# A change to a kernel

A Trainium2 kernel in raw Bass. Each change is traced through the code before it is run; then its result is given, and at the end why.

## The inputs

The reference program's inputs, by name, type and shape:

~~~text
x: float32 [128, 32, 256]
ctx_1024: float32 [128, 257, 256]
L0_xattn_wq: float32 [256, 256]
L0_xattn_wk: float32 [256, 256]
L0_xattn_wv: float32 [256, 256]
L0_attn_W_in: float32 [1024, 256]
L0_attn_b_in: float32 [1024]
L0_attn_W_gate: float32 [512, 256]
L0_attn_b_gate: float32 [512]
L0_attn_W_out: float32 [256, 512]
L0_attn_b_out: float32 [256]
L0_attn_A_log: float32 [512, 16]
L0_attn_B_mat: float32 [512, 16]
L0_attn_C_mat: float32 [512, 16]
L0_attn_D_vec: float32 [512]
L0_ffn_W_fc: float32 [1024, 256]
L0_ffn_ln_w: float32 [1024]
L0_ffn_ln_b: float32 [1024]
L0_ffn_W_proj: float32 [256, 1024]
L1_xattn_Wq: float32 [256, 256]
L1_xattn_bq: float32 [256]
L1_xattn_Wk: float32 [256, 256]
L1_xattn_bk: float32 [256]
L1_xattn_Wv: float32 [256, 256]
L1_xattn_bv: float32 [256]
L1_xattn_scale: float32 [1, 1, 256]
L1_attn_W_q: float32 [256, 256]
L1_attn_W_k: float32 [256, 256]
L1_attn_W_v: float32 [256, 256]
L1_attn_W_o: float32 [256, 256]
L1_attn_W_down_kv: float32 [256, 64]
L1_attn_W_up_k: float32 [64, 256]
L1_attn_W_up_v: float32 [64, 256]
L1_ffn_w1: float32 [1024, 256]
L1_ffn_b1: float32 [1024]
L1_ffn_w2: float32 [256, 1024]
L1_ffn_b2: float32 [256]
~~~

## The kernel

This version passes the check below. Parts that the changes do not touch are left out, as marked.

~~~python
from contextlib import ExitStack
import numpy as np
import concourse.bass as bass
from concourse import mybir
F32 = mybir.dt.float32
F32R = mybir.dt.float32r
BF16 = mybir.dt.bfloat16
ALU = mybir.AluOpType
ACT = mybir.ActivationFunctionType
AX_X = mybir.AxisListType.X
ds = bass.ds
P = 128
B = 128
T = 32
# ... lines 15 to 17 left out
GB = P // T
NG = B // GB
SG = 4
NS = NG // SG
SB = SG * GB
TS = SG * P
EI = 512
# ... lines 25 to 36 stand in the diff
HH = 8
HF = 1024
FC = HF // P
LN_EPS = 1e-5
K_EPS = 1e-6
LAG = SG
STEPS = NG + LAG + 1
RING = 6
MAGIC = 12582912.0
class Chain:
    def __init__(self, eng, sem, base=0):
        self.eng, self.sem, self.base, self.n = eng, sem, base, 0
    def __call__(self, ins):
        self.n += 1
        ins.then_inc(self.sem, 1)
        self.eng.wait_ge(self.sem, self.base + self.n)
def apart(eng):
    eng.nop(nofuse=True)
def perceiver(nc, a, out):
# ... lines 56 to 58 left out
    def sb(name, shape, dt=F32):
        return alloc(ctx, name, shape, dt)
    def sem(name):
        return ctx.enter_context(nc.semaphore(name))
    with ctx:
        x_mid = nc.dram_tensor("x_mid", (NG * P, D), F32, kind="Internal").ap()
# ... lines 65 to 73 left out
        ident = sb("ident", [P, P])
# ... lines 75 to 79 left out
        sums, tot, thr, nthr, gam = (sb(n, [P, 4]) for n in "sums tot thr nthr gam".split())
        ones = sb("ones", [P, P])
        nhalf = sb("nhalf", [P, 4])
        roots = sb("roots", [P, 8])
        s_nat = [sem(f"w2_nat{i}") for i in range(4)]
        s_abs, s_sum, s_sign, s_sign_links = (sem(n) for n in "w2_abs w2_sum w2_sign w2_sign_links".split())
# ... lines 86 to 94 left out
def loop1(nc, a, outer, alloc, g):
    stack = ExitStack()
    counted = []
    def sb(name, shape, dt=F32):
        return alloc(stack, name, shape, dt)
    def sem(name):
        s = stack.enter_context(nc.semaphore(name))
        counted.append(s)
        return s
    with stack:
# ... lines 105 to 109 left out
        w_oT = sb("w_oT", [P, CB, D])
        kbias = sb("kbias", [P, 2, D], BF16)
        ones_b = sb("ones_b", [P, P], BF16)
        epi = sb("epi", [P, D])
        bout = sb("bout", [P, D])
        cols = sb("cols", [P, 4 * CB + 2 * CB * NST])
        d_vec, b_x, b_dl, b_gh = (cols[:, k * CB:(k + 1) * CB] for k in range(4))
        a_neg = cols[:, 4 * CB:4 * CB + CB * NST].rearrange("p (c n) -> p c n", c=CB)
        w_st = cols[:, 4 * CB + CB * NST:].rearrange("p (c n) -> p c n", c=CB)
# ... lines 119 to 125 stand in the diff
        s26 = [sb(f"s26_{i}", [P, 8]) for i in range(2)]
        rat = [sb(f"rat{i}", [P, 8]) for i in range(2)]
        rk = [sb(f"rk{i}", [P, 4]) for i in range(2)]
        Gs = sb("Gs", [P, DC, GB, D])
        kvt = sb("kvt", [P, GB, DC, T])
        kse = sb("kse", [P, D])
        xcur = [sb(f"xcur{i}", [P, D]) for i in range(2)]
        xT = sb("xT", [P, DC, TS])
        qT = sb("qT", [P, DC, TS])
        bst = sb("bst", [P, 6])
        mv0, mv1 = sb("mv0", [P, 2]), sb("mv1", [P, 2])
        ve0, ve1 = sb("ve0", [P, 1]), sb("ve1", [P, 1])
        rstd0, rstd1 = sb("rstd0", [P, 1]), sb("rstd1", [P, 1])
        mx, nbias = sb("mx", [P, 1]), sb("nbias", [P, 1])
        negm, rsum, rinv = (sb(n, [P, 1]) for n in "negm rsum rinv".split())
# ... lines 141 to 148 left out
        dx = sb("dx", [P, TS])
        gate = sb("gate", [P, TS])
        abuf = [sb(f"abuf{i}", [P, 2, TS]) for i in range(2)]
        gL = [sb(f"gL{i}", [P, 2, TS]) for i in range(2)]
        gV = [gL[1], sb("gV", [P, 2, TS])]
        gP = [sb(f"gP{i}", [P, 2, TS]) for i in range(3)]
        yac = sb("yac", [P, 2, TS])
        yg = sb("yg", [P, CB, TS])
        v = {**g, **locals()}
        v["sems"] = {n: sem(n) for n in (
            "xb_ready xo_ready x0_bst x0_var x0_rstd x_bst x_var x_rstd nbias_ready lnh_ready hT_full hT_ready q_full q_ready xT_in "
# ... lines 160 to 166 stand in the diff
        prologue1(nc, a, v, sem)
        main1(nc, a, v)
        with nc.Block() as block:
            @block.gpsimd
            def _(pool):
                for s in counted:
# ... lines 173 to 181 stand in the diff
    wqT = yg[:, 2, :].rearrange("p (c n) -> p c n", c=DC)
    wkT = yg[:, 3, :].rearrange("p (c n) -> p c n", c=DC)
    ab, ey, w1, dd = (gP[0][:, k, :].rearrange("p (r n) -> p r n", r=2)[:, r, :] for k in range(2) for r in range(2))
    ln1, t5, t6, bki = (gP[1][:, k, :].rearrange("p (r n) -> p r n", r=2)[:, r, :] for k in range(2) for r in range(2))
    kl, kl2, kl3, vl = (gL[0][:, k, :].rearrange("p (r n) -> p r n", r=2)[:, r, :] for k in range(2) for r in range(2))
    hi_b, mid_b, lo_b = (gL[1][:, 0, :].bitcast(BF16).rearrange("p (r n) -> p r n", r=4)[:, r, :] for r in range(3))
    kl_n, kl_j = (gL[1][:, 1, :].rearrange("p (r n) -> p r n", r=2)[:, r, :] for r in range(2))
    left_T = qT[:, 0, 0:DC * P].rearrange("p (c n) -> p c n", c=DC)
    kst = qT[:, 1, 0:DC * P].rearrange("p (c n) -> p c n", c=DC)
# ... lines 191 to 197 stand in the diff
        def _(sp):
            sp.dma_start(wqT, a["h_wqT"]).then_inc(in_qk, 16)
            sp.dma_start(wkT, a["h_wkT"]).then_inc(in_qk, 16)
            sp.dma_start(yg[:, 0:2, 0:TS].rearrange("p c n -> p (c n)"), a["h_rows"].partition_broadcast(P)).then_inc(in_rows, 16)
            sp.dma_start(w_k[:, :, :], a["L1_xattn_Wk"].rearrange("(c p) n -> p c n", p=P)).then_inc(in_k, 16)
            sp.dma_start(wv1[:, :, :], a["L1_xattn_Wv"].rearrange("(c p) n -> p c n", p=P)).then_inc(in_k, 16)
            sp.dma_start(left_T, a["h_leftT"]).then_inc(in_k, 16)
            sp.dma_start(cols[:, :], a["h_cols"]).then_inc(in_cols, 16)
            sp.dma_start(ident[:, :], a["c_ident"]).then_inc(in_cols, 16)
            sp.dma_start(xT[:, :, :], a["h_xT"][0]).then_inc(S["xT_in"], 16)
            sp.dma_start(xcur[0][:, :], a["x"].rearrange("b t d -> (b t) d")[0:P, :]).then_inc(S["x_in"][0], 16)
            sp.dma_start(cT[0][:, :, :, :].rearrange("p b c l -> p (b c l)"), a["h_ctxT"][0]).then_inc(S["cT_in"][0], 16)
            for b in range(GB):
                sp.dma_start(left_n[0][b * T:(b + 1) * T, :], a["ctx_1024"][b, L - 1, :].partition_broadcast(T)).then_inc(S["left_in"][0], 16)
            sp.dma_start(pairmask[:, :], a["c_pairmask"]).then_inc(in_mask, 16)
            sp.dma_start(wv[:, :, :], a["L0_xattn_wv"].rearrange("(c p) n -> p c n", p=P)).then_inc(in_mask, 16)
            sp.dma_start(cx[0][:, :, :, :].rearrange("p b j d -> p b (j d)"),
                         a["ctx_1024"][0:GB, 0:2 * P, :].rearrange("b (p j) d -> p b (j d)", j=2)).then_inc(S["cx_in"][0], 16)
            sp.dma_start(w_pT[:, :, :], a["h_wpT"]).then_inc(in_w, 16)
            sp.dma_start(w_oT[:, :, :], a["h_woT"]).then_inc(in_w, 16)
            sp.wait_ge(s_act, 7)
            with nc.allow_non_contiguous_dma(reason="the left tokens' values, sixteen at a time"):
                sp.dma_start(vleft.rearrange("h b c d -> b c h d"),
# ... lines 221 to 227 stand in the diff
            pool.memset(roots[:, 4:8], -0.5).then_inc(s_set, 1)
            for i in range(2):
                pool.memset(abuf[i][:, :, :], 0.0)
            pool.wait_ge(s_set, 1)
            pool.wait_ge(s_act, 3)
            pool.tensor_tensor(kl3, kl, kl2, ALU.mult).then_inc(s_pool, 1)
# ... lines 234 to 236 left out
        def _(pe):
# ... lines 238 to 252 left out
            for c in range(DC):
                last = pe.transpose(ps_c2[:, c * P:(c + 1) * P], kl_n[:, c * P:(c + 1) * P], ident[:, :])
# ... lines 255 to 272 left out
        def _(dve):
# ... lines 274 to 301 left out
            for j in range(2):
                link(dve.tensor_scalar(kbias[:, j, :], hi_b, ident[:, 0:1], None, ALU.mult))
                for k, piece in ((1, mid_b), (2, lo_b)):
                    link(dve.scalar_tensor_tensor(out=kbias[:, j, :], in0=piece, scalar=ident[:, k:k + 1], in1=kbias[:, j, :],
# ... lines 306 to 313 left out
            link(dve.tensor_tensor(w_st, w_st, c0.unsqueeze(1).broadcast_to([P, CB, NST]), ALU.mult))
            link(dve.tensor_scalar(w_st, w_st, 0.5, None, ALU.mult))
            link(dve.tensor_scalar(d_vec, d_vec, 0.5, None, ALU.mult))
            dve.tensor_tensor(db_x[:, :], d_vec, b_x, ALU.mult)
            dve.tensor_scalar(b_gh, b_gh, 0.5, None, ALU.mult)
# ... lines 319 to 324 left out
def drain_uses():
    order = [("q", 0), ("q", 1)]
    for G in range(STEPS):
        g, sc, J = G % SG, G // SG, G - LAG
# ... lines 329 to 333 left out
            order += [("q", 2 * (sc + 1)), ("q", 2 * (sc + 1) + 1)]
    table, by_act, by_dve = {}, 0, 0
    for n, use in enumerate(order):
        table[use] = (n + 1, by_act, by_dve)
        by_act += use[0] != "wo"
        by_dve += use[0] in ("x", "wo")
# ... lines 340 to 350 stand in the diff
    ps_u, ps_m, ps_f, ps_y = v["ps_s"], v["ps_m"], v["ps_c2"], v["ps_t"]
    ps_s = ps_f
    x_mid, x_in, ctx_in = v["x_mid"], a["x"].rearrange("b t d -> (b t) d"), a["ctx_1024"]
    S = v["sems"]
    use = drain_uses()
    def filled(kind, k):
        return use[kind, k][0]
    def act_took(kind, k):
        return use[kind, k][1] + 1
    def dve_took(kind, k):
        return use[kind, k][2] + 1
    def stages(G):
        A = G if G < NG else None
        C = G - 1 if 1 <= G <= NG else None
        J = G - LAG if 0 <= G - LAG < NG else None
        Z = G - LAG - 1 if 0 <= G - LAG - 1 < NG else None
        return A, C, J, Z
    def b3(x, n):
        return x.rearrange("p (c n) -> p c n", c=n)
    def load_x(sp, G):
        if G >= 2:
            sp.wait_ge(S["xb_ready"], G - 1)
            sp.wait_ge(S["lnh_ready"], G - 1)
        sp.dma_start(xcur[G % 2][:, :], x_in[G * P:(G + 1) * P, :]).then_inc(S["x_in"][G % 2], 16)
    def load_left(sp, G):
        if G >= 2:
            sp.wait_ge(S["o_ready"], G - 1)
        for b in range(GB):
            sp.dma_start(left_n[G % 2][b * T:(b + 1) * T, :],
                         ctx_in[G * GB + b, L - 1, :].partition_broadcast(T)).then_inc(S["left_in"][G % 2], 16)
    def load_xT(sp, s):
        if s >= 1:
            sp.wait_ge(S["pj_full"], filled("q", 2 * s - 1))
        sp.dma_start(xT[:, :, :], a["h_xT"][s]).then_inc(S["xT_in"], 16)
# ... lines 385 to 393 left out
    def sync_step(sp, G):
        A, C, J, Z = stages(G)
# ... lines 396 to 410 left out
        if g == 0 and sc >= 2:
            s = sc - 2
            for h in range(2):
                sp.wait_ge(S["pj_dve"], dve_took("wo", 2 * s + h))
                sp.dma_start(x_mid[(2 * s + h) * 2 * P:(2 * s + h + 1) * 2 * P, :].rearrange("(g p) d -> p g d", p=P),
                             xb[s % 2][:, 2 * h:2 * h + 2, :]).then_inc(S["x_out"][h], 16)
    def pe_bank(pe, kind, k):
        _, by_act, by_dve = use[kind, k]
        if by_act:
            pe.wait_ge(S["pj_act"], by_act)
        if by_dve:
            pe.wait_ge(S["pj_dve"], by_dve)
    def pe_queries(pe, s, ec):
        pe.wait_ge(S["xT_in"], 16 * (s + 1))
        pe_bank(pe, "q", 2 * s + ec)
        for dc in range(DC):
            last = pe.matmul(ps_p, m_qk[:, dc, ec * P:(ec + 1) * P], xT[:, dc, :], start=(dc == 0), stop=(dc == DC - 1))
        last.then_inc(S["pj_full"], 1)
    def pe_scores(pe, G):
        pe.wait_ge(S["cT_in"][G % 2], 16 * (G // 2 + 1))
        if G % SG == 0:
            pe.wait_ge(S["pj_act"], act_took("q", 2 * (G // SG) + 1))
# ... lines 433 to 436 left out
        for dc in range(DC):
            for b in range(GB):
                t0 = (G % SG * GB + b) * T
                last = pe.matmul(ps_s[b * T:(b + 1) * T, 0:L], qT[:, dc, t0:t0 + T], cT[G % 2][:, b, dc, :],
# ... lines 441 to 453 left out
    def pe_gram(pe, G, b):
# ... lines 455 to 459 left out
        for dc in range(DC):
            for j in range(2):
                last = pe.matmul(ps_g[:, dc * D:(dc + 1) * D], cx[G % 2][:, b, j, dc * P:(dc + 1) * P],
                                 kcube[N % RING][:, j, :], start=(j == 0), stop=(j == 1))
        last.then_inc(S["g_full"], 1)
    def pe_finish(pe, G):
# ... lines 466 to 469 left out
        for half in range(2):
            for dc in range(DC):
                for r in range(4):
                    f0 = half * P + r * T
                    last = pe.matmul(fin[r * T:(r + 1) * T, :, half, :], wv1[:, dc, f0:f0 + T],
                                     Gs[:, dc, :, f0:f0 + T], start=(dc == 0), stop=(dc == DC - 1),
                                     skip_group_check=True)
        last.then_inc(S["fin_full"], 1)
    def pe_key_sums(pe, G):
# ... lines 479 to 484 left out
        for j in range(2):
            for b in range(GB):
                last = pe.matmul(ps_f[b * T:(b + 1) * T, D:2 * D], ones[:, 0:T], kcube[(G * GB + b) % RING][:, j, :],
                                 start=(j == 0), stop=(j == 1), skip_group_check=True)
        last.then_inc(S["kse_full"], 1)
    def pe_sums(pe, G):
        pe.wait_ge(S["kse_ready"], G + 1)
        pe.wait_ge(S["hT_ready"], G + 1)
        if G + 1 < NG:
            pe.wait_ge(S["x_added"], G + 2)
# ... lines 495 to 511 stand in the diff
            pe.wait_ge(v["in_w"], 32)
        if kind == "delta" and cb == 0:
            pe.wait_ge(S["hT_ready"], SG * (s + 1))
        pe_bank(pe, kind, J)
        r = {"delta": 0, "x": 4, "gate": 8}[kind] + cb
        for dc in range(DC):
            last = pe.matmul(ps_p, w_pT[:, dc, r * P:(r + 1) * P], hT[s % 2][:, dc, :], start=(dc == 0), stop=(dc == DC - 1))
        last.then_inc(S["pj_full"], 1)
    def pe_out(pe, s, h):
        if h == 0:
            pe.wait_ge(S["yg_ready"], CB * (s + 1))
        pe_bank(pe, "wo", 2 * s + h)
        for k in range(2):
            t0 = (2 * h + k) * P
            for cb in range(CB):
                last = pe.matmul(ps_p[:, k * D:(k + 1) * D], yg[:, cb, t0:t0 + P], w_oT[:, cb, :], start=(cb == 0), stop=(cb == CB - 1))
        last.then_inc(S["pj_full"], 1)
    def pe_step(pe, G):
        A, C, J, Z = stages(G)
# ... lines 531 to 534 left out
        if C is not None:
            pe.wait_ge(S["lnh_ready"], C + 1)
            if C:
                pe.wait_ge(S["ks_added"], C)
            for dc in range(DC):
                last = pe.transpose(ps_m[:, dc * P:(dc + 1) * P], lnh[:, dc * P:(dc + 1) * P], ident[:, :])
# ... lines 541 to 550 left out
        if A is not None:
# ... lines 552 to 555 left out
            for j in range(2):
                last = pe.transpose(ps_m[:, j * P:(j + 1) * P], pr[:, j * P:(j + 1) * P], ident[:, :])
# ... lines 558 to 561 left out
        if A is not None:
            pe.wait_ge(S["pT_ready"], A + 1)
            if A == 0:
                pe.wait_ge(v["in_mask"], 32)
# ... lines 566 to 571 left out
        if J is not None:
            pe_project(pe, "gate", J)
        if A is not None:
            pe_keys(pe, A, 2)
            pe.wait_ge(S["o_ready"], A + 1)
            for dc in range(DC):
                last = pe.transpose(ps_m[:, dc * P:(dc + 1) * P], o_sb[:, dc * P:(dc + 1) * P], ident[:, :])
# ... lines 579 to 586 stand in the diff
            pe.wait_ge(S["oT_ready"], A + 1)
            for dc in range(DC):
                last = pe.matmul(ps_m[:, D:2 * D], oT[:, dc, :], wv[:, dc, :], start=(dc == 0), stop=(dc == DC - 1))
            last.then_inc(S["o_full"], 1)
        if g == SG - 1 and sc < NS - 1:
            pe_queries(pe, sc + 1, 0)
        if A is not None:
            pe_keys(pe, A, 3)
        if g == 0 and sc >= 2:
            pe_out(pe, sc - 2, 1)
        if A is not None:
            pe_gram(pe, A, 0)
        if C is not None:
# ... lines 600 to 610 stand in the diff
        for i in range(2):
            if q >= 2 or J:
                act.wait_ge(S["scan_done"], NST * J + 2 * q + i - 3)
            act.activation(abuf[q % 2][:, i, :].rearrange("p (b t) -> p b t", t=T)[:, :, 1:T],
                           delta[J % 2][:, :].rearrange("p (b t) -> p b t", t=T)[:, :, 1:T], ACT.Exp,
                           scale=a_neg[:, J % CB, 2 * q + i:2 * q + i + 1]).then_inc(S["decay_ready"], 1)
    def act_weigh(act, J, q):
        t = pool_home(q)
        for i in range(2):
            act.wait_ge(S["scan_done"], NST * J + 2 * q + i + 1)
            last = act.activation(t[:, i, :], t[:, i, :], ACT.Copy, scale=w_st[:, J % CB, 2 * q + i:2 * q + i + 1])
        last.then_inc(S["scaled"], 1)
    def act_square(act, G, b, first):
        N = G * GB + b
        p, k = (2 * G + b // 2) % 2, b % 2
        if first:
# ... lines 627 to 631 left out
            for j in range(2):
                last = act.activation(ksq[:, j, :], kcube[N % RING][:, j, :], ACT.Square, accum_out=s26[p][:, 2 * k + j:2 * k + j + 1])
            last.then_inc(S["s2_ready"], 1)
        else:
# ... lines 636 to 638 left out
            for j in range(2):
                last = act.activation(junk[:, j, :], kcube[N % RING][:, j, :], ACT.Square, accum_out=s26[p][:, 4 + 2 * k + j:5 + 2 * k + j])
            last.then_inc(S["s6_ready"], 1)
    def act_normalise(act, G):
# ... lines 643 to 645 left out
        for i in range(2):
            N = G * GB + i
            t = kcube[N % RING]
            for j in range(2):
                last = act.activation(t[:, j, :], t[:, j, :], ACT.Copy, scale=rk[k % 2][:, 2 * i + j:2 * i + j + 1])
            last.then_inc(S["kn_ready"], 1)
    def act_gram(act, G, b):
# ... lines 653 to 656 left out
        act.activation(Gs[:, :, b, :], b3(ps_g, DC), ACT.Copy).then_inc(S["gs_ready"], 1)
    def act_query(act, s, ec):
        act.wait_ge(S["pj_full"], filled("q", 2 * s + ec))
        if s:
            act.wait_ge(S["s_full"], SG * s)
        act.activation(qT[:, ec, :], ps_p, ACT.Copy).then_inc(S["pj_act"], 1)
    def act_step(act, G):
        A, C, J, Z = stages(G)
# ... lines 665 to 667 left out
        if Z is not None:
            act_decay(act, Z, 7)
# ... lines 670 to 673 left out
        if J is not None:
            act.wait_ge(S["pj_full"], filled("delta", J))
            if J >= 2:
                act.wait_ge(S["decay_ready"], NST * (J - 1))
                act.wait_ge(S["pj_dve"], dve_took("x", J - 2))
            act.activation(delta[J % 2][:, :], ps_p, ACT.Relu, bias=b_dl[:, J % CB:J % CB + 1]).then_inc(S["pj_act"], 1)
        if Z is not None:
            act_weigh(act, Z, 5)
        if C is not None:
            act_gram(act, C, 1)
        if A is not None:
            act.wait_ge(S["negm_ready"], A + 1)
            if A:
                act.wait_ge(S["o_ready"], A)
                act.wait_ge(S["pT_full"], A)
            act.activation(pr[:, :], ps_s[:, 0:L], ACT.Exp, bias=negm[:, 0:1], scale=rstd0[:, 0:1],
                           accum_out=rsum[:, 0:1]).then_inc(S["p_ready"], 1)
        if J is not None:
# ... lines 692 to 699 stand in the diff
            act_square(act, A, 0, True)
        if C is not None:
            act_gram(act, C, 2)
        if J is not None:
            act_decay(act, J, 1)
        if A is not None:
            act_square(act, A, 0, False)
# ... lines 707 to 711 left out
            act_gram(act, C, 3)
        if J is not None:
            act.wait_ge(S["pj_full"], filled("gate", J))
            if J:
                act.wait_ge(S["yg_ready"], J)
            act.activation(gate[:, :], ps_p, ACT.Tanh, bias=b_gh[:, J % CB:J % CB + 1], scale=0.5).then_inc(S["pj_act"], 1)
        if A is not None:
# ... lines 719 to 724 stand in the diff
            act_normalise(act, A)
            act_square(act, A, 2, True)
        if J is not None:
            act_weigh(act, J, 2)
            act_decay(act, J, 5)
            act_weigh(act, J, 3)
        if g == SG - 1 and sc < NS - 1:
            act_query(act, sc + 1, 0)
        if A is not None:
            act_square(act, A, 2, False)
            act_gram(act, A, 0)
            act.wait_ge(S["nbias_ready"], A + 1)
            if A:
                act.wait_ge(S["hT_full"], A)
            act.activation(lnh[:, :], xcur[A % 2][:, :], ACT.Identity, bias=nbias[:, 0:1],
                           scale=rstd1[:, 0:1]).then_inc(S["lnh_ready"], 1)
        if J is not None:
            act_decay(act, J, 6)
            act_weigh(act, J, 4)
# ... lines 744 to 747 left out
    def pool_ratio(pool, G, pair):
# ... lines 749 to 751 left out
        pool.tensor_tensor(rat[p][:, :], s26[p][:, :], roots[:, :], ALU.pow).then_inc(S["rat_ready"], 1)
# ... lines 753 to 755 left out
        pool.tensor_tensor(rk[p][:, :], rat[p][:, 0:4], rat[p][:, 4:8], ALU.mult).then_inc(S["rk_ready"], 1)
    def pool_normalise(pool, G, i):
# ... lines 758 to 761 left out
        t = kcube[N % RING]
        pool.tensor_tensor(t[:, :, :], t[:, :, :], rk[1][:, 2 * i:2 * i + 2].unsqueeze(2).broadcast_to([P, 2, D]),
                           ALU.mult).then_inc(S["kp_ready"], 1)
    def pool_cube(pool, G, b):
        N = G * GB + b
        pool.wait_ge(S["s2_ready"], N + 1)
        t = kcube[N % RING]
        pool.tensor_tensor(t[:, :, :], t[:, :, :], ksq[:, :, :], ALU.mult).then_inc(S["k3_ready"], 1)
# ... lines 770 to 783 stand in the diff
        g, sc = G % SG, G // SG
        if C is not None:
            pool_ratio(pool, C, 1)
            pool_normalise(pool, C, 0)
            pool_normalise(pool, C, 1)
        if Z is not None:
            pool_add(pool, Z, 4)
        if A is not None:
            pool_cube(pool, A, 0)
        if Z is not None:
            pool_add(pool, Z, 5)
            pool_join(pool, Z)
        if A is not None:
            pool_cube(pool, A, 1)
            pool_ratio(pool, A, 0)
        if J is not None:
            pool_add(pool, J, 1)
# ... lines 801 to 807 stand in the diff
            pool_cube(pool, A, 3)
            if A + 1 < NG:
                pool_rstd0(pool, A + 1)
        if J is not None:
            pool_add(pool, J, 3)
        if A is not None:
            if sc >= 2 and g % 2 == 0:
                pool.wait_ge(S["x_out"][g // 2], 16 * (sc - 1))
            pool.tensor_tensor(xb[sc % 2][:, g, :], xcur[A % 2][:, :], bout[:, :], ALU.add).then_inc(S["xb_ready"], 1)
    def pool_rstd0(pool, G):
        pool.wait_ge(S["x0_var"], G + 1)
        if G:
            pool.wait_ge(S["p_ready"], G)
        pool.tensor_tensor(rstd0[:, :], ve0[:, :], nhalf[:, 0:1], ALU.pow).then_inc(S["x0_rstd"], 1)
    def dve_stats0(dve, G):
        dve.wait_ge(S["x_in"][G % 2], 16 * (G // 2 + 1))
        dve.bn_stats(bst[:, :], xcur[G % 2][:, :]).then_inc(S["x0_bst"], 1)
        dve.wait_ge(S["x0_bst"], G + 1)
        apart(dve)
        dve.bn_aggr(mv0[:, :], bst[:, :]).then_inc(S["mx_ready"], 1)
        dve.wait_ge(S["mx_ready"], 2 * G + 1)
        if G:
            dve.wait_ge(S["x0_rstd"], G)
        dve.tensor_scalar(ve0[:, :], mv0[:, 1:2], LN_EPS, None, ALU.add).then_inc(S["x0_var"], 1)
    def dve_scan(dve, J, q):
        if q in BY_DVE:
            k = BY_DVE.index(q)
            dst = gV[k]
            if J and k == 0:
# ... lines 837 to 856 stand in the diff
            dve.wait_ge(S["decay_ready"], NST * J + 2 * q + i + 1)
            dve.tensor_tensor_scan(dst[:, i, :], abuf[q % 2][:, i, :], ps_u[:, :], 0.0, ALU.mult, ALU.add).then_inc(S["scan_done"], 1)
    def dve_weigh(dve, Z, k, i):
        n = 2 * BY_DVE[k] + i
# ... lines 861 to 867 stand in the diff
            if Z >= CB:
                dve.wait_ge(S["pj_full"], filled("wo", 2 * (Z // CB - 1) + 1))
            dve.scalar_tensor_tensor(out=yg[:, Z % CB, :], in0=gV[k][:, i, :], scalar=w, in1=ps_y[:, :],
                                     op0=ALU.mult, op1=ALU.add).then_inc(S["y_read"], 1)
        else:
            dve.scalar_tensor_tensor(out=ps_y[:, :], in0=gV[k][:, i, :], scalar=w, in1=ps_y[:, :],
                                     op0=ALU.mult, op1=ALU.add).then_inc(S["y_state"], 1)
    def dve_keys(dve, G, b):
# ... lines 876 to 881 left out
        dve.tensor_tensor(kcube[N % RING][:, :, :], b3(ps_k[N % 2], 2), epi[:, :].unsqueeze(1).broadcast_to([P, 2, D]),
                          ALU.max).then_inc(S["kf_ready"], 1)
    def dve_out(dve, s, h):
        dve.wait_ge(S["pj_full"], filled("wo", 2 * s + h))
        dve.wait_ge(S["xb_ready"], SG * (s + 1))
        t = xb[s % 2][:, 2 * h:2 * h + 2, :]
        dve.tensor_tensor(t, t, b3(ps_p, 2), ALU.add).then_inc(S["pj_dve"], 1)
    def dve_step(dve, G):
        A, C, J, Z = stages(G)
        g, sc = G % SG, G // SG
        if Z is not None:
            dve_scan(dve, Z, 6)
# ... lines 894 to 902 left out
        if Z is not None:
            dve_scan(dve, Z, 7)
        if A is not None:
            dve.wait_ge(S["p_ready"], A + 1)
            dve.reciprocal(rinv[:, :], rsum[:, :]).then_inc(S["rinv_ready"], 1)
        if J is not None:
            dve.wait_ge(S["pj_full"], filled("x", J))
            dve.wait_ge(S["pj_act"], act_took("delta", J))
            if J:
                dve.wait_ge(S["scan_done"], NST * J)
            dve.scalar_tensor_tensor(out=ps_u[:, :], in0=ps_p, scalar=b_x[:, J % CB:J % CB + 1], in1=delta[J % 2][:, :], op0=ALU.add,
                                     op1=ALU.mult).then_inc(S["pj_dve"], 1)
        if J is not None:
            dve_scan(dve, J, 0)
        if A is not None:
            dve_keys(dve, A, 1)
            dve.wait_ge(S["pT_full"], A + 1)
            if A:
                dve.wait_ge(S["pv_full"], A)
            dve.tensor_copy(pT[:, :], ps_m[:, 0:2 * P]).then_inc(S["pT_ready"], 1)
        if Z is not None:
            dve_weigh(dve, Z, 0, 0)
            dve_weigh(dve, Z, 0, 1)
            dve_weigh(dve, Z, 1, 0)
            dve_weigh(dve, Z, 1, 1)
            dve.wait_ge(S["y_read"], Z + 1)
            dve.wait_ge(S["pacc_done"], NSUM * (Z + 1))
            dve.tensor_tensor(yg[:, Z % CB, :], yg[:, Z % CB, :], yac[:, 0, :], ALU.add).then_inc(S["y_summed"], 1)
            dve.wait_ge(S["y_summed"], Z + 1)
            dve.wait_ge(S["pj_act"], act_took("gate", Z))
            dve.scalar_tensor_tensor(out=yg[:, Z % CB, :], in0=gate[:, :], scalar=1.0, in1=yg[:, Z % CB, :], op0=ALU.add,
                                     op1=ALU.mult).then_inc(S["yg_ready"], 1)
        if A is not None:
            dve.wait_ge(S["pv_full"], A + 1)
            if A:
                dve.wait_ge(S["oT_full"], A)
            dve.wait_ge(S["left_in"][A % 2], 16 * GB * (A // 2 + 1))
            dve.scalar_tensor_tensor(out=o_sb[:, :], in0=left_n[A % 2][:, :], scalar=pr[:, L - 1:L], in1=ps_m[:, 0:D],
                                     op0=ALU.mult, op1=ALU.add).then_inc(S["o_ready"], 1)
        if J is not None:
            dve_scan(dve, J, 1)
# ... lines 944 to 949 left out
        if J is not None:
            dve_scan(dve, J, 2)
        if J is not None:
            dve_scan(dve, J, 3)
        if A is not None:
            dve.wait_ge(S["o_full"], A + 1)
            dve.wait_ge(S["rinv_ready"], A + 1)
            dve.scalar_tensor_tensor(out=xcur[A % 2][:, :], in0=ps_m[:, D:2 * D], scalar=rinv[:, 0:1], in1=xcur[A % 2][:, :],
                                     op0=ALU.mult, op1=ALU.add).then_inc(S["x_added"], 1)
            dve.wait_ge(S["x_added"], A + 1)
# ... lines 960 to 965 stand in the diff
            dve.transpose(kvt[:, :, :, :].rearrange("p b c e -> p (b c e)"), ps_f[:, 0:D]).then_inc(S["kvt_ready"], 1)
            if C:
                dve.wait_ge(S["kst_full"], C)
            dve.tensor_copy(kse[:, :], ps_f[:, D:2 * D]).then_inc(S["kse_ready"], 1)
        if A is not None:
            dve.wait_ge(S["x_bst"], 2 * A + 2)
            dve.tensor_scalar(ve1[:, :], mv1[:, 1:2], LN_EPS, None, ALU.add).then_inc(S["x_var"], 1)
        if g == 0 and sc >= 2:
            dve_out(dve, sc - 2, 0)
        if J is not None:
            dve_scan(dve, J, 4)
        if A is not None:
            dve_keys(dve, A, 3)
        if C is not None:
            dve.wait_ge(S["kvt_ready"], C + 1)
            kv = kv_all[:, C * GB:(C + 1) * GB, :, :].rearrange("p b c e -> p (b c) e")
            kvn = kvt[:, :, :, :].rearrange("p b c e -> p (b c) e")
            dve.scalar_tensor_tensor(out=kv, in0=kvn[:, :, 0:HD], scalar=pairmask[:, 0:1],
# ... lines 984 to 995 stand in the diff
            ks = ks_all[:, C * GB:(C + 1) * GB, :]
            dve.tensor_tensor(ks, ks, sums, ALU.add).then_inc(S["ks_added"], 1)
        if J is not None:
            dve_scan(dve, J, 5)
        if C is not None:
            kv = kv_all[:, C * GB:(C + 1) * GB, :, :].rearrange("p b c e -> p (b c) e")
            kvn = kvt[:, :, :, :].rearrange("p b c e -> p (b c) e")
            dve.wait_ge(S["kv_half"], C + 1)
            dve.scalar_tensor_tensor(out=kv, in0=kvn[:, :, HD:2 * HD], scalar=pairmask[:, 1:2],
# ... lines 1005 to 1015 stand in the diff
            sp.wait_ge(v["s_left"], 16)
            for h in range(HH):
                sp.dma_start(kv_all[h * HD:(h + 1) * HD, :, :, :].rearrange("p b c d -> p (b c d)"),
                             v["vleft_dram"][h].rearrange("b c d -> (b c d)").partition_broadcast(HD)).then_inc(v["s_left"], 16)
            for G in range(STEPS):
                sync_step(sp, G)
# ... lines 1022 to 1030 left out
        def _(act):
# ... lines 1032 to 1035 left out
            for k in range(4):
# ... lines 1037 to 1039 left out
                junk2 = Gs[:, :, :, :].rearrange("p c b n -> p (c b n)")
# ... lines 1041 to 1047 left out
        def _(dve):
            dve_stats0(dve, 0)
            dve.wait_ge(v["in_mask"], 32)
            for G in range(STEPS):
                dve_step(dve, G)
                if G == 0:
                    dve.wait_ge(v["s_left"], 16 * (1 + HH))
# ... lines 1055 to 1062 stand in the diff
        return alloc(stack, name, shape, dt)
    def sem(name):
        return stack.enter_context(nc.semaphore(name))
    with stack:
        rows2 = sb("rows2", [P, 3 * D + HF])
        W = {
            "fcT": sb("fcT", [P, DC, HF], F32R),
# ... lines 1070 to 1091 left out
        v = {**g, "W": W, "sem": sem, "v_e": v_e, "nmagic": nmagic, "ln_eps": ln_eps, "rms_eps": rms_eps, "rows2": rows2}
# ... lines 1093 to 1095 left out
def prologue2(nc, a, v, sb):
    W, sem, ident = v["W"], v["sem"], v["ident"]
# ... lines 1098 to 1106 left out
    s_first, s_in, s_small, s_kv, s_crow, s_dn = (sem(f"w2_{n}") for n in "first in small kv crow dn".split())
# ... lines 1108 to 1119 left out
    with nc.Block() as block:
        @block.sync
        def _(sp):
            for dst, src in first:
                sp.dma_start(dst, src).then_inc(s_first, 16)
            for dst, src in loads:
                sp.dma_start(dst, src).then_inc(s_in, 16)
            sp.wait_ge(s_in, 16 * len(loads))
        @block.gpsimd
        def _(pool):
# ... lines 1130 to 1133 left out
            pool.tensor_copy(W["identb"][:, :], ident[:, :])
# ... lines 1135 to 1182 left out
def main2(nc, a, v, sb):
    W, ident, isp, nhalf, kv_all, ks_all, x_mid, out = (v[k] for k in "W ident isp nhalf kv_all ks_all x_mid out_flat".split())
    roots, nmagic, ln_eps, rms_eps = (v[k] for k in "roots nmagic ln_eps rms_eps".split())
    ps_c1, ps_cf, ps_d, ps_e1, ps_e2, fb = v["ps_t"], v["ps_kv"][0], v["ps_s"], v["ps_m"], v["ps_c2"], v["ps_kv"][1]
    names = ("c_in c_var c_rstd c_h c_turn c_hi c_hT c_fc c_gelu c_bn c_gr c_gn c_gturn c_gT c_proj c_xpc x3 "
# ... lines 1188 to 1192 left out
             "f_max f_i f_qs h_m h_i h_qs h_ds").split()
    S = {n: v["sem"](n) for n in names}
    x_c, x_p, x3, x3b, x4, x4b, x5, x5b, y = (sb(n, [P, D]) for n in "x_c x_p x3 x3b x4 x4b x5 x5b y".split())
    hc, hd, he = (sb(n, [P, D]) for n in "hc hd he".split())
# ... lines 1197 to 1199 left out
    hdT, qfT, heT, qTe, kTe, oTe = (sb(n, [P, DC, P]) for n in "hdT qfT heT qTe kTe oTe".split())
    kq, ksq, qcube = (sb(n, [P, D]) for n in ("kq", "ksq2", "qcube"))
# ... lines 1202 to 1219 left out
    sm = {n: sb("sm_" + n, [P, w]) for n, w in dict(
        c_bn=6, c_mv=2, c_ve=1, g_ve=1, d_ve=1, e_ve=1, f_ve=1, h_ve=1, c_r=1, g_bn=12, g_mv=2, g_r=1, d_bn=6, d_mv=2, d_r=1, s26=2, rr=2, d_is=1, e_bn=6, e_mv=2, e_r=1,
# ... lines 1222 to 1232 left out
    def pe_body(pe, s):
# ... lines 1234 to 1238 left out
        if g is not None:
            after(pe, "c_h", g)
            after(pe, "x3", g - 2)
            turn(ps_c1, hc[:, :], DC, ident[:, :]).then_inc(S["c_turn"], 1)
# ... lines 1243 to 1285 left out
        if g is not None:
            after(pe, "d_k3", g)
            turn(ps_d, qcube[:, :], DC, ident[:, :]).then_inc(S["d_qturn"], 1)
        g = s[3]
        if g is not None:
            after(pe, "e_h", g)
            turn(ps_e1, he[:, :], DC, ident[:, :]).then_inc(S["e_turn"], 1)
# ... lines 1293 to 1323 left out
        if g is not None:
            after(pe, "c_gn", g)
            for hh in range(2):
                last = turn(ps_cf[:, hh, :], gn[:, hh * 512:(hh + 1) * 512], 4, ident[:, :])
# ... lines 1328 to 1339 left out
        if g is not None:
# ... lines 1341 to 1343 left out
            turn(ps_d, hd[:, :], DC, ident[:, :]).then_inc(S["d_turn"], 1)
        g = s[4]
        if g is not None:
            after(pe, "e_o", g)
            turn(ps_e2, o_e[:, :], DC, ident[:, :]).then_inc(S["e_oturn"], 1)
# ... lines 1349 to 1365 left out
    def act_body(act, s):
# ... lines 1367 to 1377 left out
        if g is not None:
            after(act, "d_kf", g)
            act.activation(ksq[:, :], kq[:, :], ACT.Square, accum_out=sm["s26"][:, 1:2]).then_inc(S["d_s2"], 1)
# ... lines 1381 to 1386 left out
        if g is not None:
            after(act, "d_k3", g)
            act.activation(ksq[:, :], qcube[:, :], ACT.Square, accum_out=sm["s26"][:, 0:1]).then_inc(S["d_s6"], 1)
# ... lines 1390 to 1419 left out
        if g is not None:
            after(act, "f_hqd", g)
            act.activation(hqb[:, :], hq[:, :], ACT.Identity, bias=nmagic[:, 0:1]).then_inc(S["f_hq"], 1)
# ... lines 1423 to 1429 left out
        if g is not None:
            after(act, "f_qd", g)
            act.activation(fqb[:, :], fq[:, :], ACT.Identity, bias=nmagic[:, 0:1]).then_inc(S["f_q"], 1)
# ... lines 1433 to 1462 left out
    def pool_body(pool, s):
        g = s[0]
        if g is not None:
# ... lines 1466 to 1468 left out
            pool.tensor_tensor(sm["c_r"][:, :], sm["c_ve"][:, :], nhalf[:, 0:1], ALU.pow).then_inc(S["c_rstd"], 1)
# ... lines 1470 to 1492 left out
        if g is not None:
            after(pool, "d_s2", g)
            after(pool, "d_qturn", g - 1)
            pool.tensor_tensor(qcube[:, :], kq[:, :], ksq[:, :], ALU.mult).then_inc(S["d_k3"], 1)
# ... lines 1497 to 1506 left out
        if g is not None:
# ... lines 1508 to 1510 left out
            pool.tensor_tensor(sm["e_r"][:, :], sm["e_ve"][:, :], nhalf[:, 0:1], ALU.pow).then_inc(S["e_rstd"], 1)
        g = s[2]
        if g is not None:
            after(pool, "d_s6", g)
            pool.tensor_tensor(sm["rr"][:, :], sm["s26"][:, :], roots[:, 3:5], ALU.pow).then_inc(S["d_r"], 1)
# ... lines 1516 to 1526 left out
        if g is not None:
# ... lines 1528 to 1530 left out
            pool.tensor_tensor(sm["g_r"][:, :], sm["g_ve"][:, :], nhalf[:, 0:1], ALU.pow).then_inc(S["c_gr"], 1)
        g = s[6]
        if g is not None:
# ... lines 1534 to 1536 left out
            pool.tensor_tensor(sm["h_r"][:, :], sm["h_ve"][:, :], nhalf[:, 0:1], ALU.pow).then_inc(S["f_hrstd"], 1)
# ... lines 1538 to 1551 left out
        if g is not None:
            after(pool, "f_eps", g)
            pool.tensor_tensor(sm["f_r"][:, :], sm["f_ve"][:, :], nhalf[:, 0:1], ALU.pow).then_inc(S["f_rstd"], 1)
        g = s[1]
        if g is not None:
# ... lines 1557 to 1563 left out
            pool.tensor_tensor(sm["d_r"][:, :], sm["d_ve"][:, :], nhalf[:, 0:1], ALU.pow).then_inc(S["d_rstd"], 1)
# ... lines 1565 to 1802 left out
def laid_out(i):
# ... lines 1804 to 1816 left out
    c0[0:NST] = i["L0_attn_C_mat"][0]
# ... lines 1818 to 1845 left out
~~~

## The check

Each version is built for the chip and then run in the instruction-level simulator with its race detector on. The run must end, and the outputs must be finite and agree with the reference within bounds. A version can fail by a data race, a semaphore race, a deadlock, NaN or inf, wrong values, a read of memory that it has not written, or a refusal by the build. The simulator fills memory that was never written with NaN and refuses most reads of bytes that still belong to an earlier tile. The race detector takes semaphore waits and drains, with what follows from them, as order. Queue order serves between TensorE's matmuls and transposes, except in the row-tile case below; on another engine it does not order a compute instruction's write after an earlier compute instruction's read, whatever the distance. It also counts as data races, when nothing orders them, two engines on one PSUM bank and 32-partition quadrant, reads included; two matmuls from different row tiles of one tiling mode into one bank and quadrant; and two Pool instructions in which different Q7 cores both read or both write the same 16 partitions, the cores being counted from each operand's start partition. A wait on an engine's compute instruction covers its earlier compute instructions. Most reads of SBUF or PSUM bytes last written under another tensor's name are refused, padding included.

## Change 1, to the kernel above

~~~diff
--- before.py
+++ after.py
@@ -25,12 +25,10 @@
 CB = EI // P
 NST = 16
 NPAIR = NST // 2
-BY_POOL = (1, 2, 3, 4, 5)
+BY_POOL = (0, 1, 2, 3, 4, 5)
 BY_DVE = (6, 7)
-BY_PE = tuple(q for q in range(NPAIR) if q not in BY_POOL and q not in BY_DVE)
-NPE = len(BY_PE)
 NADD = len(BY_POOL)
-NSUM = NADD + 1
+NSUM = NADD
 NACC = 2 * len(BY_DVE) - 1
 H = 16
 HD = 16
@@ -119,7 +117,6 @@
         db_x = sb("db_x", [P, CB])
         left_n = [sb(f"left_n{i}", [P, D]) for i in range(2)]
         pairmask = sb("pairmask", [P, 2])
-        diag = sb("diag", [P, CB, 2 * NPE, P])
         kcube = [sb(f"kcube{i}", [P, 2, D]) for i in range(RING)]
         ksq = sb("ksq", [P, 2, D])
         junk = sb("junk", [P, 2, D], BF16)
@@ -160,7 +157,7 @@
             "s_full mx_ready negm_ready p_ready rinv_ready pT_full pT_ready pv_full o_ready oT_full oT_ready o_full x_added "
             "k_full kf_ready s2_ready k3_ready s6_ready rat_ready rk_ready kn_ready kp_ready g_full gs_ready fin_full kse_full kse_ready "
             "kst_full kvt_ready kv_half kv_added ks_added "
-            "pj_full pj_act pj_dve delta_ready dx_ready gate_ready decay_ready scaled scan_done y_full pacc_done "
+            "pj_full pj_act pj_dve delta_ready dx_ready gate_ready decay_ready scaled scan_done pacc_done "
             "y_read y_state y_summed yg_ready").split()}
         for n in ("cT_in", "cx_in", "x_in", "left_in", "x_out"):
             v["sems"][n] = [sem(f"{n}{i}") for i in range(2)]
@@ -173,9 +170,9 @@
                     pool.sem_clear(s)
 def prologue1(nc, a, v, sem):
     (ident, isp, nhalf, roots, ones, kv_all, ks_all, m_qk, wv, w_k, wv1, w_pT, w_oT, kbias, ones_b, epi, bout, cols, a_neg,
-     w_st, d_vec, b_x, b_gh, db_x, left_n, pairmask, diag, abuf, gL, gP, yg, qT) = (v[k] for k in (
+     w_st, d_vec, b_x, b_gh, db_x, left_n, pairmask, abuf, gL, gP, yg, qT) = (v[k] for k in (
         "ident isp nhalf roots ones kv_all ks_all m_qk wv w_k wv1 w_pT w_oT kbias ones_b epi bout cols a_neg "
-        "w_st d_vec b_x b_gh db_x left_n pairmask diag abuf gL gP yg qT").split())
+        "w_st d_vec b_x b_gh db_x left_n pairmask abuf gL gP yg qT").split())
     ps_t, ps_c2, ps_s, ps_m, vleft = v["ps_t"], v["ps_c2"], v["ps_s"], v["ps_m"], v["vleft_dram"]
     rows = yg[:, 0:2, :].rearrange("p c (r n) -> p (c r) n", n=D)
     bk, scale, c0 = rows[:, 0, :], rows[:, 1, :], rows[:, 2, 0:NST]
@@ -191,7 +188,7 @@
     qsum, ls, lr = (qT[:, 1, DC * P + 4 * k:DC * P + 4 * k + 4] for k in range(3))
     in_rows, in_qk, in_k, in_cols, in_mask, in_w = (sem(f"pro_{n}") for n in "rows qk k cols mask w".split())
     s_set, s_act, s_dve, s_own, s_pe, s_pool, s_left = (sem(f"pro_{n}") for n in "set act dve own pe pool left".split())
-    v["in_mask"], v["in_w"], v["s_left"], v["s_diag"] = in_mask, in_w, s_left, sem("pro_diag")
+    v["in_mask"], v["in_w"], v["s_left"] = in_mask, in_w, s_left
     S, cT, cx, xT, xcur = (v[k] for k in "sems cT cx xT xcur".split())
     with nc.Block() as block:
         @block.sync
@@ -221,7 +218,8 @@
                              vl.rearrange("p (c h d) -> p c h d", c=DC, h=HH)).then_inc(s_left, 16)
         @block.gpsimd
         def _(pool):
-            pool.memset(nhalf[:, :], -0.5)
+            pool.memset(nhalf[:, 0:1], -0.5)
+            pool.memset(nhalf[:, 1:2], -1.0)
             pool.memset(ones[:, :], 1.0)
             pool.memset(ones_b[:, :], 1.0)
             pool.memset(roots[:, 0:4], 0.5)
@@ -340,11 +338,11 @@
     return table
 def main1(nc, a, v):
     (ident, ones, nhalf, roots, kv_all, ks_all, cx, cT, m_qk, wv, w_k, wv1, w_pT, w_oT, kbias, ones_b, epi, bout, a_neg, w_st, d_vec,
-     b_x, b_dl, b_gh, db_x, left_n, pairmask, diag, kcube, ksq, junk, s26, rat, rk, Gs, kvt, kse, xcur, xT, qT, bst, mv0, mv1,
+     b_x, b_dl, b_gh, db_x, left_n, pairmask, kcube, ksq, junk, s26, rat, rk, Gs, kvt, kse, xcur, xT, qT, bst, mv0, mv1,
      ve0, ve1, rstd0, rstd1, nbias, mx, negm, rsum, rinv, pr, pT, o_sb, oT, lnh, xb, hT, delta, dx, gate, abuf, gL, gV, gP, yac, yg) = (
         v[k] for k in (
             "ident ones nhalf roots kv_all ks_all cx cT m_qk wv w_k wv1 w_pT w_oT kbias ones_b epi bout a_neg w_st d_vec "
-            "b_x b_dl b_gh db_x left_n pairmask diag kcube ksq junk s26 rat rk Gs kvt kse xcur xT qT bst mv0 mv1 "
+            "b_x b_dl b_gh db_x left_n pairmask kcube ksq junk s26 rat rk Gs kvt kse xcur xT qT bst mv0 mv1 "
             "ve0 ve1 rstd0 rstd1 nbias mx negm rsum rinv pr pT o_sb oT lnh xb hT delta dx gate abuf gL gV gP yac yg").split())
     ps_k = [v["ps_kv"][0][:, i, :] for i in range(2)]
     ps_g, ps_p = (v["ps_kv"][1][:, i, :] for i in range(2))
@@ -495,17 +493,6 @@
         for c in range(DC):
             last = pe.transpose(ps_m[:, c * P:(c + 1) * P], kse[:, c * P:(c + 1) * P], ident[:, :])
         last.then_inc(S["kst_full"], 1)
-    def pe_states(pe, J, q):
-        k = BY_PE.index(q)
-        if k == 0 and J == 0:
-            pe.wait_ge(v["s_diag"], CB * 2 * NPE)
-        pe.wait_ge(S["scan_done"], NST * J + 2 * q + 2)
-        if k == 0 and J:
-            pe.wait_ge(S["y_read"], J)
-        for i in range(2):
-            last = pe.matmul(ps_y[:, :], diag[:, J % CB, 2 * k + i, :], pe_home(J, q)[:, i, :], start=(k == 0 and i == 0),
-                             stop=(k == NPE - 1 and i == 1))
-        last.then_inc(S["y_full"], 1)
     def pe_project(pe, kind, J):
         s, cb = divmod(J, CB)
         if kind == "delta" and J == 0:
@@ -579,8 +566,6 @@
             last.then_inc(S["oT_full"], 1)
         if C is not None:
             pe_finish(pe, C)
-        if J is not None:
-            pe_states(pe, J, 0)
         if g == 0 and sc >= 2:
             pe_out(pe, sc - 2, 0)
         if A is not None:
@@ -600,11 +585,10 @@
             pe_sums(pe, C)
         if g == SG - 1 and sc < NS - 1:
             pe_queries(pe, sc + 1, 1)
-    def pe_home(J, q):
-        return gL[0]
+    gP = gP + [gL[0]]
     def pool_home(q):
         k = BY_POOL.index(q)
-        return yac if k == 0 else gP[(k - 1) % 3]
+        return yac if k == 0 else gP[(k - 1) % 4]
     def act_decay(act, J, q):
         if q == 0:
             act.wait_ge(S["pj_act"], act_took("delta", J))
@@ -692,8 +676,8 @@
             act.wait_ge(S["pj_full"], filled("x", J))
             act.wait_ge(S["pj_dve"], dve_took("x", J))
             if J:
-                act.wait_ge(S["pacc_done"], NSUM * (J - 1) + 1)
-            act.activation(dx[:, :], ps_p, ACT.Identity, bias=db_x[:, J % CB:J % CB + 1],
+                act.wait_ge(S["y_read"], J)
+            act.activation(ps_y[:, :], ps_p, ACT.Identity, bias=db_x[:, J % CB:J % CB + 1],
                            scale=d_vec[:, J % CB:J % CB + 1]).then_inc(S["pj_act"], 1)
             act_decay(act, J, 0)
         if A is not None:
@@ -719,6 +703,7 @@
             act_square(act, A, 1, False)
         if J is not None:
             act_decay(act, J, 3)
+            act_weigh(act, J, 0)
             act_weigh(act, J, 1)
             act_decay(act, J, 4)
         if A is not None:
@@ -770,14 +755,11 @@
     def pool_add(pool, J, q):
         k = BY_POOL.index(q)
         pool.wait_ge(S["scaled"], NADD * J + k + 1)
-        if k == 0:
-            pool.wait_ge(S["pj_act"], act_took("x", J))
-            pool.tensor_tensor(yac[:, 0, :], yac[:, 0, :], dx[:, :], ALU.add).then_inc(S["pacc_done"], 1)
-        else:
-            pool.wait_ge(S["pacc_done"], NSUM * J + k)
-            pool.tensor_tensor(yac[:, :, :], yac[:, :, :], pool_home(q)[:, :, :], ALU.add).then_inc(S["pacc_done"], 1)
+        if k > 1:
+            pool.wait_ge(S["pacc_done"], NSUM * J + k - 1)
+        pool.tensor_tensor(yac[:, :, :], yac[:, :, :], pool_home(q)[:, :, :], ALU.add).then_inc(S["pacc_done"], 1)
     def pool_join(pool, J):
-        pool.wait_ge(S["pacc_done"], NSUM * J + NADD)
+        pool.wait_ge(S["pacc_done"], NSUM * J + NADD - 1)
         pool.tensor_tensor(yac[:, 0, :], yac[:, 0, :], yac[:, 1, :], ALU.add).then_inc(S["pacc_done"], 1)
     def pool_step(pool, G):
         A, C, J, Z = stages(G)
@@ -801,7 +783,12 @@
         if A is not None:
             pool_cube(pool, A, 2)
             pool.wait_ge(S["x_var"], A + 1)
+            if A:
+                pool.wait_ge(S["lnh_ready"], A)
+            pool.tensor_tensor(nbias[:, :], mv1[:, 0:1], nhalf[:, 1:2], ALU.mult).then_inc(S["x_rstd"], 1)
             pool.tensor_tensor(rstd1[:, :], ve1[:, :], nhalf[:, 0:1], ALU.pow).then_inc(S["x_rstd"], 1)
+            pool.wait_ge(S["x_rstd"], 2 * A + 2)
+            pool.tensor_tensor(nbias[:, :], nbias[:, :], rstd1[:, :], ALU.mult).then_inc(S["nbias_ready"], 1)
         if J is not None:
             pool_add(pool, J, 2)
         if A is not None:
@@ -837,20 +824,15 @@
                 dve.wait_ge(S["y_state"], NACC * (J - 1) + 2)
             elif J:
                 dve.wait_ge(S["y_read"], J)
-        elif q in BY_PE:
-            k = BY_PE.index(q)
-            dst = pe_home(J, q)
-            if J:
-                dve.wait_ge(S["y_full"], J)
         else:
             k = BY_POOL.index(q)
             dst = pool_home(q)
             if k == 0 and J:
                 dve.wait_ge(S["y_summed"], J)
-            elif k >= 4:
-                dve.wait_ge(S["pacc_done"], NSUM * J + k - 2)
+            elif k >= 5:
+                dve.wait_ge(S["pacc_done"], NSUM * J + k - 4)
             elif k and J:
-                dve.wait_ge(S["pacc_done"], NSUM * (J - 1) + (k + 4 if k + 3 < NADD else k + 1))
+                dve.wait_ge(S["pacc_done"], NSUM * (J - 1) + (k + 4 if k + 4 < NADD else k))
         if q == 0:
             dve.wait_ge(S["pj_dve"], dve_took("x", J))
         for i in range(2):
@@ -861,7 +843,7 @@
         w = w_st[:, Z % CB, n:n + 1]
         dve.wait_ge(S["scan_done"], NST * Z + n + 1)
         if k == 0 and i == 0:
-            dve.wait_ge(S["y_full"], NPE * (Z + 1))
+            dve.wait_ge(S["pj_act"], act_took("x", Z))
         else:
             dve.wait_ge(S["y_state"], NACC * Z + 2 * k + i)
         if k == 1 and i == 1:
@@ -960,6 +942,8 @@
             dve.bn_stats(bst[:, :], xcur[A % 2][:, :]).then_inc(S["x_bst"], 1)
             dve.wait_ge(S["x_bst"], 2 * A + 1)
             apart(dve)
+            if A:
+                dve.wait_ge(S["nbias_ready"], A)
             dve.bn_aggr(mv1[:, :], bst[:, :]).then_inc(S["x_bst"], 1)
         if C is not None:
             dve.wait_ge(S["fin_full"], C + 1)
@@ -984,12 +968,6 @@
                                      in1=kv, op0=ALU.mult, op1=ALU.add).then_inc(S["kv_half"], 1)
         if g == 0 and sc >= 2:
             dve_out(dve, sc - 2, 1)
-        if A is not None:
-            dve.wait_ge(S["x_rstd"], A + 1)
-            if A:
-                dve.wait_ge(S["lnh_ready"], A)
-            dve.scalar_tensor_tensor(out=nbias[:, :], in0=mv1[:, 0:1], scalar=-1.0, in1=rstd1[:, :], op0=ALU.mult,
-                                     op1=ALU.mult).then_inc(S["nbias_ready"], 1)
         if C is not None:
             dve.wait_ge(S["kst_full"], C + 1)
             sums = ps_m[:, 0:D].rearrange("p (c b k) -> p b c k", c=DC, b=GB)[:, :, :, 0]
@@ -1005,11 +983,6 @@
                                      in1=kv, op0=ALU.mult, op1=ALU.add).then_inc(S["kv_added"], 1)
         if A is not None and A + 1 < NG:
             dve_stats0(dve, A + 1)
-    def dve_diagonals(dve):
-        for cb in range(CB):
-            for i in range(2 * NPE):
-                n = 2 * BY_PE[i // 2] + i % 2
-                dve.tensor_scalar(diag[:, cb, i, :], ident[:, :], w_st[:, cb, n:n + 1], None, ALU.mult).then_inc(v["s_diag"], 1)
     with nc.Block() as block:
         @block.sync
         def _(sp):
@@ -1055,8 +1028,6 @@
                     dve.tensor_tensor(kv_all[:, :, :, :], kv_all[:, :, :, :],
                                       ks_all[:, :, :].unsqueeze(3).broadcast_to([P, B, DC, HD]), ALU.mult).then_inc(v["s_left"], 16)
                     dve.wait_ge(v["s_left"], 16 * (2 + HH))
-                if G == 2:
-                    dve_diagonals(dve)
 def loop2(nc, a, outer, alloc, g):
     stack = ExitStack()
     def sb(name, shape, dt=F32):
~~~

### Trace

1. The diff, in order.
 - Constants: `BY_POOL` gains 0, `BY_PE` and `NPE` go, NADD = 6, `NSUM = NADD` = 6, NACC stays 3.
 - `diag` [P, CB, 2*NPE, P], semaphore `y_full` and `s_diag` go.
 - `nhalf` [P,4]: column 0 set to -0.5, column 1 to -1.0, columns 2 and 3 no longer set here.
 - `pe_states` and its call go; `pe_home` goes.
 - `gP` gains gL[0] as a fourth buffer; `pool_home` uses mod 4.
 - ACT writes the x term into `ps_y` instead of `dx`, waiting on `y_read`; `act_weigh(act, J, 0)` is added.
 - `pool_add` and `pool_join` counts change.
 - `nbias` moves from DVE to Pool with `x_rstd` counted by two; DVE gains a wait on `nbias_ready`.
 - `dve_scan` loses the PE branch; its thresholds change. `dve_weigh` waits on `pj_act`. `dve_diagonals` goes.

2. Counts of `pacc_done`. Printed Pool calls per J are add 1, 2 and 3 in the step of J, then 4, 5 and join in the next. `BY_POOL.index(q)` is now q, so the adds have k = 1..5, plus the join: 6 increments, and NSUM = 6. No call adds q = 0, whose home is `yac` itself. Add k = 2 waits for 6J + 1, k = 5 for 6J + 4, the join for 6J + 5. DVE waits for `NSUM * (Z + 1)`, which the join reaches. The counts agree.

3. Counts of `scaled`. ACT weighs 0, 1, 2, 3, 4 in the step of J and 5 in the following step as Z, so six per J. Add k = 1 waits for 6J + 2, which covers the scaling of `yac` by weigh 0 and of gP[0] by weigh 1. The first add needs no earlier add, and its `yac` data comes from ACT through that wait. This closes.

4. Reuse of Pool homes. q = 1 and q = 5 share gP[0]; q = 2, 3, 4 take gP[1], gP[2], gL[0]. Scan 5 waits for 6J + 1, the add of q = 1. At J = 1, scan 1 waits for 0 + 5, the add of q = 5; scans 2, 3, 4 wait for 2, 3, 4, their own previous adds. Every reuse is covered.

5. The statistics. At A = 0 DVE writes mv1, then ve1 and signals `x_var`. Pool waits `x_var >= 1`, writes nbias (x_rstd 1) and rstd1 (x_rstd 2), waits 2, multiplies in place and signals `nbias_ready`. At A = 1 Pool waits `lnh_ready >= 1`, so ACT has read both operands. DVE waits `nbias_ready >= 1` before overwriting mv1, and Pool's earlier reads of mv1 and ve1 are covered by that same wait. ACT waits `nbias_ready`, which covers rstd1. The -1.0 comes from the new memset at column 1. All operands lie in SBUF, so Pool may use them. This closes.

6. `nhalf` columns 2 and 3: printed readers use `nhalf[:, 0:1]` or `nhalf[:, 1:2]`. Some readers may sit in lines left out; nothing printed reads the unset columns.

7. The x term. ACT writes `ps_y` after `y_read >= J`, and `y_read` is the last DVE read of `ps_y` for J - 1. DVE's first weigh waits `act_took("x", Z)`. ACT reads `ps_p` and writes `ps_y`, different PSUM allocations, and both accesses are legal for ScalarE under the Trainium skill's PSUM page. Since `y_read` for Z = J - 1 is produced in DVE's weigh block, its position in DVE's order matters to ACT too.

8. Does DVE's order still suit the new home of q = 0? The removed branch made scan 0 write gL[0] after `y_full >= J`, a PE count. Now q = 0 takes:
 `k = BY_POOL.index(q)`, k = 0, and `if k == 0 and J: dve.wait_ge(S["y_summed"], J)`.
 Before the change that wait belonged to q = 1.

9. The order in `dve_step` for one step, unchanged by the diff: `dve_scan(dve, Z, 6)`, `dve_scan(dve, Z, 7)`, the x operation into `ps_u`, `dve_scan(dve, J, 0)`, `dve_keys(dve, A, 1)`, the pT copy, then the Z block with four `dve_weigh` calls and the addition `.then_inc(S["y_summed"], 1)`, and only later `dve_scan(dve, J, 1)`. So q = 1 stood after the Z block, while q = 0 stands before it.

10. Trips by hand, LAG = 4. G = 4: J = 0, Z None. Scan 0 skips the wait since J is 0. The Z block does not run; `y_summed` = 0. Scans 0 to 5 run.
 G = 5: J = 1, Z = 0. Scans (0,6) and (0,7) run. The x operation runs if PE and ACT deliver delta and x. Then scan (1,0) issues `wait_ge(y_summed, 1)`. `y_summed` is still 0: its only printed increment is in the Z = 0 block, behind this wait on the same queue.

11. Could another engine raise `y_summed`? The printed increment is DVE's own, once per Z, followed by `dve.wait_ge(S["y_summed"], Z + 1)`. That exact count leaves no room for a second incrementer. The step of Z = 0 cannot occur before G = 5 either, as Z = G - 5. The wait therefore depends on an instruction that the same in-order engine has not reached.

12. Could the x operation stop sooner? ACT's x activation at J = 1 waits for `pj_dve`, raised by DVE's x operation before scan 0, and then `y_read >= 1`, which also needs the Z block. That leaves ACT stuck as well, as a consequence rather than as a release. A middle step such as J = 10 would have the same shape, and is never reached.

13. Earlier failures on the way to G = 5. The new accesses before it are the ones in steps 3 to 7 at J = 0. gL[0] as home of q = 4 was last used in the prologue. The first ACT write of `ps_y` at J = 0 has no DVE weigh beside it, as Z = 0 comes in G = 5. No race shows in the printed lines.

14. Weighing: the self-wait of DVE in step 10 is certain on every schedule, at the first J above 0. Unset columns of `nhalf` are only a possibility in unprinted lines. The forecast is a deadlock: DVE waits at scan (1,0) for a `y_summed` that it would itself raise later.

Verdict before the run: it deadlocks (chance of passing: 3 in 100).

### Result

The version deadlocked.

~~~text
DeadlockException: Deadlock detected!
simulate(): machine quiescent with 23 timeline(s) still parked — deadlock:
  Core 0: DVE waits for an instruction of its own.
  The program has branches, so an instruction said to be still to come may never run.
  Core 0: DVE is stuck at I-11328 (EventSemaphore, just before kernel.py:840): y_summed (Sem167) is 0 and must be >= 1. DVE I-11353 (TensorTensor, kernel.py:912) would add 1, but comes 16 instructions after this wait, on the same engine; 31 more instructions would add to it.
  Core 0: SP is stuck at I-303 (DMACopy, kernel.py:390): g_full (Sem145) is 19 and must be >= 20. PE I-1294 (Matmult, kernel.py:460) would add 1, but comes 3 instructions after I-1291, where PE is stuck; 108 more instructions would add to it.
  Core 0: PE is stuck at I-1291 (Matmult, kernel.py:460): gs_ready (Sem146) is 18 and must be >= 19. ACT I-5597 (Activation, ke
~~~

## Trying a fix

Step 10 found this self-wait: DVE at line 840 needs `y_summed` 1, while line 912 raises it 16 instructions later. Repair needs a home other than `yac` for q = 0, since scan 0 precedes the Z block. Step 12's ACT wait hides another cycle: `y_read` needs the Z block, behind a scan needing ACT's later decay 0.

~~~diff
--- before.py
+++ after.py
@@ -26,5 +26,5 @@
 NST = 16
 NPAIR = NST // 2
-BY_POOL = (0, 1, 2, 3, 4, 5)
+BY_POOL = (1, 0, 2, 3, 4, 5)
 BY_DVE = (6, 7)
 NADD = len(BY_POOL)
@@ -780,5 +780,5 @@
             pool_ratio(pool, A, 0)
         if J is not None:
-            pool_add(pool, J, 1)
+            pool_add(pool, J, 0)
         if A is not None:
             pool_cube(pool, A, 2)
@@ -885,4 +885,8 @@
         if Z is not None:
             dve_scan(dve, Z, 7)
+            dve_weigh(dve, Z, 0, 0)
+            dve_weigh(dve, Z, 0, 1)
+            dve_weigh(dve, Z, 1, 0)
+            dve_weigh(dve, Z, 1, 1)
         if A is not None:
             dve.wait_ge(S["p_ready"], A + 1)
@@ -904,8 +908,4 @@
             dve.tensor_copy(pT[:, :], ps_m[:, 0:2 * P]).then_inc(S["pT_ready"], 1)
         if Z is not None:
-            dve_weigh(dve, Z, 0, 0)
-            dve_weigh(dve, Z, 0, 1)
-            dve_weigh(dve, Z, 1, 0)
-            dve_weigh(dve, Z, 1, 1)
             dve.wait_ge(S["y_read"], Z + 1)
             dve.wait_ge(S["pacc_done"], NSUM * (Z + 1))
~~~

q = 1 takes `yac` after the Z block. q = 0 takes gP[0] and waits for 6(J - 1) + 5, the add of q = 5; the first add still waits for 6J + 2, covering both scalings. The early weighs raise `y_read` before scan 0, so ACT can reach decay 0. Scan 0 now depends on Pool's `pool_cube(pool, A, 0)`, whose inputs likely precede it. Unset `nhalf` columns in unprinted readers remain the main risk. Chance of passing: 80 in 100.

The patched version passed the check.

The run confirms that both waits can now be met in every trip of the check; the patched version was not run on a chip. The patch cures the fault and keeps the change. Against the kernel before change 1, scan 0 takes on another dependence: it now waits for Pool's add of q = 5 of the previous J instead of PE's `y_full`. The try said that the repair needs a home other than `yac` for q = 0, which is too strict: by the printed order, moving scan 0 behind the Z block would remove both cycles too, with `yac` kept as its home. That the inputs of `pool_cube` come early was a guess at left-out lines. The moved `dve_weigh` calls and the new home were not run apart.

## Why change 1 failed

The deciding rule comes from the code: one in-order DVE stream cannot pass a wait, so an increment that it issues later cannot release it. Before change 1, scan 0 waited for `y_full`, which PE raised, and the `y_summed` wait belonged to q = 1, whose scan stands after the Z block.

The second fault follows the same rule over two engines. ACT cannot pass the wait `act.wait_ge(S["y_read"], J)` to reach `act_decay(act, J, 0)`, and DVE cannot pass scan 0, which needs that decay, to reach the weighs that raise `y_read`. Before the change ACT waited there for `NSUM * (J - 1) + 1` of `pacc_done`, which Pool raised without the Z block. A new home for q = 0 therefore does not suffice by the printed order; the patch also moves the weighs.

A chip would hang too; the Trainium skill's page on debugging hangs names unsatisfiable semaphore waits as a cause.

The trace in hindsight. The forecast was right, and by the right cause. Steps 8 to 10 decided it, and they hold; step 11 holds too, since every increment of `y_summed` that the message counts agrees with one per group, NG = 32. Step 12 found ACT's `y_read` wait but took it only as a consequence of the first stall. By the printed order it closes a cycle of its own through `act_decay(act, J, 0)`, which would remain if only the `y_summed` wait were cured. Step 6 rested on left-out lines for columns 2 and 3 of `nhalf`; the patched version keeps those memsets and passed, so the check met no harm from the unset columns.

To carry over. When a change moves an index into another branch of a helper and so gives it a different wait, find where each call with that index stands in its engine's program, and check that the awaited increment is not issued later on the same engine, starting with the first trip on which the wait is active. Do the same for each wait that the change gives another engine, following it through what that engine issues afterwards.
